# A change to a kernel

A Trainium2 kernel in raw Bass. Each change is traced through the code before it is run; then its result is given, and at the end why.

## The inputs

From the reference program:

~~~python
kernel_name = 'mk_conv_seq_d2_conv_nchw96_r2_13c71b'
~~~

The reference program's inputs, by name, type and shape:

~~~text
x: float32 [16, 48, 32, 32]
L0_conv_fc1_w: float32 [48, 48]
L0_conv_fc1_b: float32 [48]
L0_conv_fc1_s: float32 [48]
L0_conv_fc1_t: float32 [48]
L0_conv_ew: float32 [96, 96]
L0_conv_eb: float32 [96]
L0_conv_es: float32 [96]
L0_conv_et: float32 [96]
L0_conv_fc2_w: float32 [48, 96]
L0_conv_fc2_b: float32 [48]
L0_conv_fc2_s: float32 [48]
L0_conv_fc2_t: float32 [48]
L1_conv_w_f: float32 [192, 96, 3, 3]
L1_conv_b_f: float32 [192]
L1_conv_w_b: float32 [192, 96, 3, 3]
L1_conv_b_b: float32 [192]
L1_conv_w_proj: float32 [48, 96]
L1_conv_gamma: float32 [48]
L1_conv_beta: float32 [48]
~~~

## The kernel

This version passes the check below. Parts that the changes do not touch are left out, as marked.

~~~python
from contextlib import ExitStack
import concourse.bass as bass
from concourse import mybir
F32 = mybir.dt.float32
F32R = mybir.dt.float32r
U16 = mybir.dt.uint16
ALU = mybir.AluOpType
ACT = mybir.ActivationFunctionType
AX_X = mybir.AxisListType.X
P = 128
B, C, H, W = 16, 48, 32, 32
O = 2 * C
WS = 8
NODES = WS * WS
K = 9
PAIRS = B // 2
WROWS = H // WS
GROUPS = WROWS * PAIRS
WIN = 2 * (W // WS)
GN = WIN * NODES
HG = GN // 2
CHUNK = 512
CHUNKS = GROUPS * HG // CHUNK
HALF = 64
TOP = HALF + C
E9 = NODES * K
SLOT = (W + 1) * B + 2
TAPS = 3
BX = B // 2
NX = BX * W
EPS = 1e-5
LOWEST = -3.0e38
def split(t):
    return t.rearrange("p (h n) -> p h n", h=2)
def build(nc, xs, xrow, w1, ones_sel, col1, jcol, wedge, edge_scale, edge_shift, ident9, w2, col2,
          wl, wp, gb, comb, out):
    yf_d = nc.dram_tensor("yf_d", [C, GROUPS, 2, HG], F32, kind="Internal").ap()
    yhi_d = nc.dram_tensor("yhi_d", [C, GROUPS, 2, HG], F32, kind="Internal").ap()
    ylo_d = nc.dram_tensor("ylo_d", [C, GROUPS, 2, HG], F32, kind="Internal").ap()
    nr_d = nc.dram_tensor("nr_d", [3, CHUNKS, 2, 2, HG], F32, kind="Internal").ap()
    idx_d = nc.dram_tensor("idx_d", [GROUPS, WIN, NODES, K], U16, kind="Internal").ap()
    x1_d = nc.dram_tensor("x1_d", [H, C, B, W], F32, kind="Internal").ap()
    hist_d = nc.dram_tensor("hist_d", [H, 2, C, B, W], F32, kind="Internal").ap()
    with ExitStack() as ctx:
        def sem(name):
            return ctx.enter_context(nc.semaphore(name))
        def sb_in(stack):
            return lambda name, shape, dt: stack.enter_context(nc.sbuf_tensor(name, shape, dt))
        sb = sb_in(ctx)
        xh_hi = sb("xh_hi", [P, H, SLOT], F32R)
# ... lines 51 to 93 left out
            x1 = a("x1", [P, 2, GN], F32)
        with ExitStack() as s2:
            a = sb_in(s2)
            wl_raw = a("wl_raw", [P, 2, 2, TAPS, TOP], F32)
            wl_hi = a("wl_hi", [P, 2, 2, TAPS, TOP], F32R)
            wl_lo = a("wl_lo", [P, 2, 2, TAPS, TOP], F32R)
            ti = a("ti", [P, 2, NX], F32)
            tf = a("tf", [P, 2, NX], F32)
            tg = a("tg", [P, 2, NX], F32)
            to = a("to", [P, 2, NX], F32)
            cu = a("cu", [P, 2, NX], F32)
            cv = a("cv", [P, 2, NX], F32)
            c2 = a("c2", [P, 2, NX], F32)
            tc = a("tc", [P, 2, NX], F32)
            h2 = a("h2", [C, 2, 2, NX], F32)
        with ExitStack() as s3:
            a = sb_in(s3)
            wp_sb = a("wp_sb", [O, HALF], F32)
            gb_sb = a("gb_sb", [P, 2], F32)
            comb_sb = a("comb_sb", [P, 2, P], F32)
            hp = a("hp", [O, 2, 2, B * W], F32)
            y_sb = a("y_sb", [P, H // 2, B * W], F32)
            bst = a("bst", [P, H // 2, 6], F32)
            mv = a("mv", [P, 2], F32)
            st = a("st", [P, 8], F32)
            x1r = a("x1r", [P, 2, B * W], F32)
            act_y = a("act_y", [P, 2, B * W], F32)
            fin = a("fin", [P, 2, B * W], F32)
        pz = ctx.enter_context(nc.psum_tensor("pz", [P, 4, 512], F32))
        ps = [ctx.enter_context(nc.psum_tensor(f"ps{i}", [P, 512], F32)) for i in range(4)]
        p_fc1 = ps[0:2]
        p_nrm = ps[2]
        p_keys = ps[0]
        p_ab = ps[1:3]
        p_fc2 = ps[3]
        p_comb = ps[2]
        names = """pool_passed dve_passed consts0 x_in0 x_in1 fc1_done y_ready y_sq_ready nrm_done y_hi_ready y_split
            y_stored0 y_stored1 nrm_ready norm_parts nrows_ready nrows_stored t1_ready zeros_set
            consts1 edge_parts edge_w y_loaded0 y_loaded1 x_loaded0 x_loaded1 xres_loaded0 xres_loaded1
            ab_mm ab_copied ab_hi_ready ab_split xn_ready keys_done topk_done topk_parts idx_stored0
            idx_stored1 idx_here0 idx_here1 onehots z_done gelus maxed fc2_done z2_ready x1_ready
            x1_stored0 x1_stored1 x1_sum x1_hi own_set
            wl_loaded wl_scaled wl_split scan_init gates tanhs cells cell_parts tanh_c h2_ready h_hi
            h_lo hist0 hist1
            consts2 wp_ready hp_loaded0 hp_loaded1 y_mm y_kept y_stats fold comb_mm stat x1r0 x1r1
            relus summed out0 out1""".split()
        S = {n: sem(n) for n in names}
        block = ctx.enter_context(nc.Block())
        def reg(v, lo, n):
            return slice(v + lo, v + lo + n) if isinstance(v, int) else bass.ds(v + lo, n)
        def later(v, n=1):
            return not isinstance(v, int) or v >= n
        def nth(j, b, k):
            return j * 2 + (b + k), (b + k) % 2, j + (b + k) // 2
        def exists(g):
            return not isinstance(g, int) or 0 <= g < GROUPS
        def turns(engine, turn):
            for b in range(2):
                turn(0, b)
            with engine.Fori(1, GROUPS // 2 - 2) as j:
                for b in range(2):
                    turn(j, b)
            for j in (GROUPS // 2 - 2, GROUPS // 2 - 1):
                for b in range(2):
                    turn(j, b)
        def passed(engine, name):
            engine.sem_inc(S[name], 1)
        def one_row(t, i):
            return t[:, reg(i, 0, 1)].rearrange("p o n -> p (o n)")
        def h_rows(t, row, x):
            at = (W + 1) * BX * x + 1
            return t[0:C, reg(row, 0, 1), at:at + (W + 1) * BX] \
                .rearrange("p o (b w) -> p (o b) w", w=W + 1)[:, :, 0:W]
        @block.sync
        def _(sp):
            sp.dma_start(w1_sb[:], w1).then_inc(S["consts0"], 16)
            sp.dma_start(sel_sb[:], ones_sel).then_inc(S["consts0"], 16)
            sp.dma_start(col1_sb[:], col1).then_inc(S["consts0"], 16)
            def load_x(c, b):
                sp.dma_start(x_in[:, b], xs[:, reg(c, 0, 1)].rearrange("p o n -> p (o n)")) \
                    .then_inc(S[f"x_in{b}"], 16)
            def store_y(c, b, src, dst):
                for h in range(2):
                    sp.dma_start(dst[:, reg(c * 2, 0, 2), h],
                                 split(src[HALF * h:HALF * h + C, b].bitcast(F32))).then_inc(S[f"y_stored{b}"], 16)
            load_x(0, 0)
            load_x(1, 1)
            with sp.Fori(0, CHUNKS // 2 - 1) as j:
                for b in range(2):
                    sp.wait_ge(S["y_split"], j * 2 + b + 1)
                    store_y(j * 2 + b, b, y0, yf_d)
                    store_y(j * 2 + b, b, y0_hi, yhi_d)
                    store_y(j * 2 + b, b, y0_lo, ylo_d)
                    sp.wait_ge(S["fc1_done"], j * 2 + b + 1)
                    load_x(j * 2 + 2 + b, b)
            for b in range(2):
                c = CHUNKS - 2 + b
                sp.wait_ge(S["y_split"], c + 1)
                store_y(c, b, y0, yf_d)
                store_y(c, b, y0_hi, yhi_d)
# ... lines 194 to 210 left out
            def load_y(g, b, n):
                if later(g, 2):
                    sp.wait_ge(S["ab_mm"], g * 2 - 2)
                for src, at in ((yhi_d, 0), (ylo_d, HALF)):
                    sp.dma_start(y_hl[at:at + C, b].bitcast(F32), src[:, reg(g, 0, 1)].rearrange("c o h n -> c (o h n)")) \
                        .then_inc(S[f"y_loaded{b}"], 16)
            def load_x(g, b, n):
                if later(g, 2):
                    sp.wait_ge(S["keys_done"], g - 1)
                sp.dma_start(xl[0:C, b], yf_d[:, reg(g, 0, 1)].rearrange("c o h n -> c (o h n)")) \
                    .then_inc(S[f"x_loaded{b}"], 16)
                for q, dst in ((0, side[0:C, b]), (1, xl[HALF:HALF + 1, b]), (2, xr[HALF:HALF + 1, b])):
                    src = nr_d[q, reg(n, 0, 1), :, b]
                    if q == 0:
                        src = src.to_broadcast([C, 2, HG])
                    sp.dma_start(split(dst), src).then_inc(S[f"x_loaded{b}"], 16)
            def load_xres(g, b, n):
                sp.dma_start(side[HALF:TOP, b], xrow[:, reg(g, 0, 1)].rearrange("c o n -> c (o n)")) \
                    .then_inc(S[f"xres_loaded{b}"], 16)
            def pass_idx(g, b, n):
                sp.wait_ge(S["topk_done"], g + 1)
                sp.dma_start(idx_d[reg(g, 0, 1)].rearrange("o (t s) n k -> (o s n) t k", s=2),
                             idx[:, b, :, 0:K]).then_inc(S[f"idx_stored{b}"], 16)
                sp.wait_ge(S[f"idx_stored{b}"], n * 16 + 16)
                sp.dma_start(ib[HALF * b:HALF * b + HALF],
                             idx_d[reg(g, 0, 1)].rearrange("o w n k -> o w (n k)")
                             .to_broadcast([HALF, WIN, E9])).then_inc(S[f"idx_here{b}"], 16)
            def store_x1(g, b, n):
                sp.wait_ge(S["x1_ready"], g + 1)
                wr = g // PAIRS
                p = g % PAIRS
                for h in range(2):
                    dst = x1_d[reg(wr * WS, 0, WS), :, reg(p, h * PAIRS, 1)]
                    sp.dma_start(dst.rearrange("r c o w -> c (r o) w"),
                                 x1[HALF:TOP, b].rearrange("c (h r w) -> c h r w", h=2, w=W)[:, h]) \
                        .then_inc(S[f"x1_stored{b}"], 16)
# ... lines 247 to 255 left out
            def turn(j, b):
                for k, stage in ((2, load_y), (2, pass_idx), (4, load_x), (-1, store_x1), (1, load_xres)):
                    if exists(nth(j, b, k)[0]):
                        stage(*nth(j, b, k))
            turns(sp, turn)
            store_x1(GROUPS - 1, 1, GROUPS // 2 - 1)
            for b in range(2):
                sp.wait_ge(S[f"x1_stored{b}"], 32 * (GROUPS // 2))
            sp.dma_start(wl_raw[:], wl).then_inc(S["wl_loaded"], 16)
            def store_h(s, x):
                sp.wait_ge(S["h2_ready"], s * 4 + (2 * x + 2))
                for d, row in ((0, s), (1, s * -1 + (H - 1))):
                    dst = hist_d[reg(row, 0, 1), d, :, BX * x:BX * x + BX].rearrange("o c b w -> (o c) (b w)")
                    sp.dma_start(dst, h2[:, x, d]).then_inc(S[f"hist{x}"], 16)
            with sp.Fori(0, H) as s:
                for x in range(2):
                    store_h(s, x)
            for x in range(2):
                sp.wait_ge(S[f"hist{x}"], 32 * H)
            sp.dma_start(wp_sb[:], wp).then_inc(S["consts2"], 16)
            sp.dma_start(gb_sb[:], gb).then_inc(S["consts2"], 16)
            sp.dma_start(comb_sb[:], comb).then_inc(S["consts2"], 16)
            def load_h(i, b):
                for q in range(2):
                    sp.dma_start(hp[:, b, q], hist_d[reg(i, 16 * q, 1)].rearrange("o d c b w -> (o d c) (b w)")) \
                        .then_inc(S[f"hp_loaded{b}"], 16)
            def load_x1r(i, b):
                for q in range(2):
                    sp.dma_start(x1r[HALF * q:HALF * q + C, b],
                                 x1_d[reg(i, 16 * q, 1)].rearrange("o c b w -> (o c) (b w)")) \
                        .then_inc(S[f"x1r{b}"], 16)
            load_h(0, 0)
            load_h(1, 1)
            load_x1r(0, 0)
            load_x1r(1, 1)
            with sp.Fori(0, 7) as j:
                for b in range(2):
                    sp.wait_ge(S["y_mm"], j * 2 + b + 1)
                    load_h(j * 2 + b + 2, b)
            def store_out(i, b):
                sp.wait_ge(S["summed"], i + 1)
                for q in range(2):
                    sp.dma_start(out[reg(i, 16 * q, 1)].rearrange("o c b w -> (o c) (b w)"),
                                 fin[HALF * q:HALF * q + C, b]).then_inc(S[f"out{b}"], 16)
            with sp.Fori(0, 7) as j:
                for b in range(2):
                    store_out(j * 2 + b, b)
                    load_x1r(j * 2 + b + 2, b)
            for b in range(2):
                store_out(14 + b, b)
            for b in range(2):
                sp.wait_ge(S[f"out{b}"], 32 * 8)
        @block.tensor
        def _(pe):
            pe.wait_ge(S["consts0"], 48)
            def norms(c, b):
                pe.wait_ge(S["y_sq_ready"], c + 1)
                pe.matmul(p_nrm[0:2 * CHUNKS, :], sel_sb[:, c], y0_sq[:, b],
                          start=(c == 0), stop=(c == CHUNKS - 1)).then_inc(S["nrm_done"], 1)
            for c in range(CHUNKS):
                b = c % 2
                pe.wait_ge(S[f"x_in{b}"], 16 * (c // 2 + 1))
                if c >= 2:
                    pe.wait_ge(S["y_sq_ready"], c - 1)
                pe.matmul(p_fc1[b][:, :], w1_sb[:, :], x_in[:, b], start=True, stop=True) \
                    .then_inc(S["fc1_done"], 1)
                if c >= 1:
                    norms(c - 1, 1 - b)
# ... lines 324 to 326 left out
            def keys(g, b, n):
                pe.wait_ge(S["xn_ready"], g + 1)
                if later(g):
                    pe.wait_ge(S["topk_parts"], g * 3 - 1)
                for w in range(WIN):
                    lo, at = NODES * w, NODES * (w // 2)
                    mm = pe.matmul(p_keys[HALF * (w % 2):HALF * (w % 2) + HALF, at:at + NODES],
                                   xl[0:HALF + 1, b, lo:lo + NODES], xr[0:HALF + 1, b, lo:lo + NODES],
                                   start=True, stop=True)
                mm.then_inc(S["keys_done"], 1)
            def edges(g, b, n):
                pe.wait_ge(S[f"y_loaded{b}"], n * 32 + 32)
                for k in range(2):
                    if later(g):
                        pe.wait_ge(S["ab_copied"], g * 2 + (k - 1))
                    for q in range(2):
                        at = 2 * NODES * (2 * k + q)
                        lhs = y_hl[:, b, at:at + 2 * NODES]
                        o = p_ab[k][:, 2 * O * q:2 * O * q + 2 * O]
                        pe.matmul(o, lhs, we_hi[:].rearrange("p a o -> p (a o)"), start=True, stop=False)
                        mm = pe.matmul(o, lhs, we_lo[:].rearrange("p a o -> p (a o)"), start=False, stop=True)
                    mm.then_inc(S["ab_mm"], 1)
# ... lines 349 to 362 left out
            def fc2(g, b, n):
                pe.wait_ge(S["maxed"], g * 4 + 4)
                if later(g):
                    pe.wait_ge(S["z2_ready"], g)
                pe.matmul(p_fc2[HALF:TOP, :], w2_sb[:, :], hmax[:, b], start=True, stop=True) \
                    .then_inc(S["fc2_done"], 1)
            def turn(j, b):
                def gathers(*which):
                    for k, q in which:
                        g, buf, _ = nth(j, b, k)
                        if exists(g):
                            gather(g, q, buf)
# ... lines 375 to 389 left out
            pe.wait_ge(S["x1_ready"], GROUPS)
            pe.wait_ge(S["wl_split"], 2)
            pe.wait_ge(S["scan_init"], 6)
            def step(s, x):
                if later(s):
                    pe.wait_ge(S["h_hi"], s * 4 + (2 * x - 2))
                for m in range(2):
                    if later(s):
                        pe.wait_ge(S["tanhs"], s * 16 + (8 * x + 4 * m - 12))
                    for d in range(2):
                        row = s if d == 0 else s * -1 + (H - 1)
                        o = pz[0:TOP, 2 * x + m, NX * d:NX * d + NX]
                        n = 0
                        for src, wgt in ((xh_hi, wl_hi), (xh_hi, wl_lo), (xh_lo, wl_hi)):
                            if n == 6 and m == 0 and d == 0 and later(s):
                                pe.wait_ge(S["h_lo"], s * 4 + (2 * x - 2))
                            for t in range(TAPS):
                                at = (W + 1) * BX * x + t
                                rhs = src[0:TOP, reg(row, 0, 1), at:at + (W + 1) * BX] \
                                    .rearrange("p o (b w) -> p (o b) w", w=W + 1)[:, :, 0:W]
                                mm = pe.matmul(o, wgt[0:TOP, d, m, t], rhs, start=(n == 0), stop=(n == 8))
                                n += 1
                    mm.then_inc(S["gates"], 1)
            for x in range(2):
                step(0, x)
            with pe.Fori(1, H) as s:
                for x in range(2):
                    step(s, x)
            pe.wait_ge(S["wp_ready"], 1)
            pe.wait_ge(S["tanhs"], 16 * H)
            def project(i, b, n):
                pe.wait_ge(S[f"hp_loaded{b}"], n * 32 + 32)
                if later(n):
                    pe.wait_ge(S["y_kept"], i - 1)
                for q in range(2):
                    mm = pe.matmul(ps[b][HALF * q:HALF * q + HALF, :], wp_sb[:, :], hp[:, b, q],
                                   start=True, stop=True)
                mm.then_inc(S["y_mm"], 1)
            project(0, 0, 0)
            project(1, 1, 0)
            with pe.Fori(1, H // 4) as j:
                for b in range(2):
                    project(j * 2 + b, b, j)
            pe.wait_ge(S["fold"], 1)
            for q in range(2):
                mm = pe.matmul(p_comb[:, 4 * q:4 * q + 2], comb_sb[:, q], mv[:, :], start=True, stop=True)
            mm.then_inc(S["comb_mm"], 1)
        @block.scalar
        def _(act):
            act.wait_ge(S["t1_ready"], 2)
            for c in range(CHUNKS):
                b = c % 2
                act.wait_ge(S["fc1_done"], c + 1)
                if c >= 2:
                    act.wait_ge(S[f"y_stored{b}"], 96 * (c // 2))
                    act.wait_ge(S["nrm_done"], c - 1)
                    act.wait_ge(S["y_split"], c - 1)
                act.activation(y0[:, b], p_fc1[b][:, :], ACT.Identity, bias=t1[:, 1:2], scale=col1_sb[:, 1:2]) \
                    .then_inc(S["y_ready"], 1)
                act.activation(y0_sq[:, b], p_fc1[b][:, :], ACT.Square, bias=t1[:, 1:2], scale=col1_sb[:, 1:2]) \
                    .then_inc(S["y_sq_ready"], 1)
            act.wait_ge(S["nrm_done"], CHUNKS)
            act.activation(nrm[:], p_nrm[0:2 * CHUNKS, :], ACT.Sqrt).then_inc(S["nrm_ready"], 1)
            act.wait_ge(S["edge_w"], 2)
            act.wait_ge(S["nrows_stored"], 48)
            def copy_ab(g):
                for k in range(2):
                    act.wait_ge(S["ab_mm"], g * 2 + (k + 1))
                    if k == 0 and later(g):
                        act.wait_ge(S["ab_split"], g)
                    bank = p_ab[k][:, 0:4 * O].rearrange("p (q a o) -> p q a o", q=2, a=2)
                    to_windows = ab[:, 4 * k:4 * k + 4].rearrange("p (q s) o -> p q s o", s=2)
                    for s in range(2):
                        rows = slice(HALF * s, HALF * s + HALF)
                        act.activation(to_windows[0:HALF, :, s], bank[rows, :, 1], ACT.Copy)
                        ins = act.activation(to_windows[HALF:P, :, s], bank[rows, :, 0], ACT.Copy)
                    ins.then_inc(S["ab_copied"], 1)
            def gelu(g, q):
                for s in range(2):
                    act.wait_ge(S["z_done"], g * 8 + (2 * q + s + 1))
                    if q >= 2 or later(g):
                        act.wait_ge(S["maxed"], g * 4 + (q - 1))
                    act.activation(gel[:, q % 2, s].rearrange("p (h n) -> p h n", h=2),
                                   pz[0:O, 2 * s:2 * s + 2, 0:E9 // 2], ACT.Gelu).then_inc(S["gelus"], 1)
            def fc2_out(g):
                act.wait_ge(S["fc2_done"], g + 1)
                if later(g):
                    act.wait_ge(S["x1_ready"], g)
                act.activation(z2[HALF:TOP], p_fc2[HALF:TOP, :], ACT.Identity, bias=t2[HALF:TOP, 1:2],
                               scale=col2_sb[HALF:TOP, 1:2]).then_inc(S["z2_ready"], 1)
            def turn(j, b):
                if exists(nth(j, b, 1)[0]):
                    copy_ab(nth(j, b, 1)[0])
                if exists(nth(j, b, -1)[0]):
                    fc2_out(nth(j, b, -1)[0])
                for k, q in ((0, 2), (0, 3), (1, 0), (1, 1)):
                    if exists(nth(j, b, k)[0]):
                        gelu(nth(j, b, k)[0], q)
# ... lines 488 to 490 left out
            turns(act, turn)
            fc2_out(GROUPS - 1)
            act.wait_ge(S["scan_init"], 6)
            def step(s, x, last=False):
                for m, (low, high) in enumerate(((ti, tf), (tg, to))):
                    for d in range(2):
                        if d == 0:
                            act.wait_ge(S["gates"], s * 4 + (2 * x + m + 1))
                        if d == 0 and later(s):
                            if m == 0:
                                act.wait_ge(S["cell_parts"], s * 2 + (x - 1))
                            else:
                                act.wait_ge(S["h2_ready"], s * 4 + (2 * x - 2))
                        for dst, at in ((low, 0), (high, HALF)):
                            act.activation(dst[HALF * d:HALF * d + C, x],
                                           pz[at:at + C, 2 * x + m, NX * d:NX * d + NX], ACT.Tanh) \
                                .then_inc(S["tanhs"], 1)
                act.wait_ge(S["cells"], s * 2 + (x + 1))
                act.activation(tc[0:TOP, x], c2[0:TOP, x], ACT.Tanh, scale=0.5).then_inc(S["tanh_c"], 1)
                if last:
                    return
                for d, row in ((0, s + 1), (1, s * -1 + (H - 2))):
                    act.wait_ge(S["h2_ready"], s * 4 + (2 * x + d + 1))
                    act.activation(h_rows(xh_hi, row, x), h2[:, x, d].rearrange("p (b w) -> p b w", w=W),
                                   ACT.Copy).then_inc(S["h_hi"], 1)
            for x in range(2):
                step(0, x)
            with act.Fori(1, H - 1) as s:
                for x in range(2):
                    step(s, x)
            for x in range(2):
                step(H - 1, x, last=True)
            for x in range(2):
                act.wait_ge(S[f"hist{x}"], 32 * H)
            def keep(i, b):
                act.wait_ge(S["y_mm"], i + 1)
                act.activation(one_row(y_sb, i), ps[b][:, :], ACT.Copy).then_inc(S["y_kept"], 1)
            with act.Fori(0, H // 4) as j:
                for b in range(2):
                    keep(j * 2 + b, b)
            act.wait_ge(S["stat"], 3)
            act.activation(st[:, 3:4], st[:, 2:3], ACT.Sqrt).then_inc(S["stat"], 1)
            act.wait_ge(S["stat"], 8)
            def relu(i, b):
                act.activation(act_y[:, b], one_row(y_sb, i), ACT.Relu, bias=st[:, 7:8], scale=st[:, 5:6]) \
                    .then_inc(S["relus"], 1)
            relu(0, 0)
            relu(1, 1)
            with act.Fori(1, H // 4) as j:
                for b in range(2):
                    act.wait_ge(S["summed"], j * 2 + b - 1)
                    relu(j * 2 + b, b)
        @block.gpsimd
        def _(pool):
            for t in (xh_hi, xh_lo):
                pool.memset(t[:].bitcast(F32), 0.0).then_inc(S["zeros_set"], 1)
            pool.wait_ge(S["zeros_set"], 2)
            pool.memset(xh_hi[32:HALF].bitcast(F32), 1.0).then_inc(S["zeros_set"], 1)
            pool.wait_ge(S["zeros_set"], 3)
            pool.memset(xh_hi[32:C].bitcast(F32), 0.0).then_inc(S["zeros_set"], 1)
            pool.wait_ge(S["nrows_stored"], 48)
            for b in range(2):
# ... lines 553 to 558 left out
            def unit(g, b, n):
                pool.wait_ge(S[f"x_loaded{b}"], n * 64 + 64)
                pool.tensor_tensor(xr[0:C, b], xl[0:C, b], side[0:C, b], ALU.mult).then_inc(S["xn_ready"], 1)
# ... lines 562 to 584 left out
                def rows(t, h):
                    return t[HALF:TOP, reg(wr * WS, 0, WS), reg(p * (W + 1), h * PAIRS * (W + 1) + 1, W)]
                def part(t, h):
                    return t.rearrange("c (h r w) -> c h r w", h=2, w=W)[:, h]
# ... lines 589 to 598 left out
            def turn(j, b):
                for k, stage in ((3, unit), (1, split_ab), (-1, residual)):
                    if exists(nth(j, b, k)[0]):
                        stage(*nth(j, b, k))
# ... lines 603 to 610 left out
        def _(dve):
            dve.wait_ge(S["consts0"], 48)
            dve.tensor_tensor(t1[:, 0:1], col1_sb[:, 0:1], col1_sb[:, 1:2], ALU.mult).then_inc(S["t1_ready"], 1)
            dve.wait_ge(S["t1_ready"], 1)
            dve.tensor_tensor(t1[:, 1:2], t1[:, 0:1], col1_sb[:, 2:3], ALU.add).then_inc(S["t1_ready"], 1)
            for c in range(CHUNKS):
                b = c % 2
                dve.wait_ge(S["y_ready"], c + 1)
                if c >= 2:
                    dve.wait_ge(S[f"y_stored{b}"], 96 * (c // 2))
                dve.tensor_copy(y0_hi[:, b], y0[:, b]).then_inc(S["y_hi_ready"], 1)
                dve.wait_ge(S["y_hi_ready"], c + 1)
                dve.tensor_tensor(y0_lo[:, b], y0[:, b], y0_hi[:, b].bitcast(F32), ALU.subtract) \
                    .then_inc(S["y_split"], 1)
            dve.wait_ge(S["nrm_ready"], 1)
            dve.tensor_scalar(nmax[:], nrm[:], 1e-12, None, ALU.max).then_inc(S["norm_parts"], 1)
# ... lines 627 to 632 left out
            EP = S["edge_parts"]
# ... lines 634 to 649 left out
            TP = S["topk_parts"]
            keys_of = [p_keys[:, NODES * t:NODES * t + NODES] for t in range(4)]
            def topk(g, b, n, part):
# ... lines 653 to 663 left out
                for t in range(4):
# ... lines 665 to 669 left out
                    else:
                        ins = dve.max_index(idx[:, b, t, 8:16], val8[:, t, 8:16], keys2[:, t])
                ins.then_inc(S["topk_done"] if part == 3 else TP, 1)
            def one_hot(g, b, n, q):
                if q == 0:
                    dve.wait_ge(S[f"idx_here{b}"], n * 16 + 16)
                if q >= 2 or later(g):
                    dve.wait_ge(S["z_done"], g * 8 + (2 * q - 2))
                at = HALF * b
                dve.tensor_scalar(onehot[0:HALF, q % 2], ib[at:at + HALF, 2 * q:2 * q + 2],
                                  jcol_sb[at:at + HALF, 0:1], None, ALU.is_equal).then_inc(S["onehots"], 1)
            def maxima(g, b, n, q):
                dve.wait_ge(S["gelus"], g * 8 + (2 * q + 2))
                if q == 0 and later(g, 2):
                    dve.wait_ge(S["fc2_done"], g - 1)
                at = HG * (q // 2) + 2 * WS * (q % 2)
                dst = hmax[:, b, HG * (q // 2):HG * (q // 2) + HG] \
                    .rearrange("p (r w c) -> p w r c", r=WS, c=WS)[:, 2 * (q % 2):2 * (q % 2) + 2]
                dve.tensor_reduce(dst, gel[:, q % 2].rearrange("p w (r c k) -> p w r c k", r=WS, k=K),
                                  AX_X, ALU.max).then_inc(S["maxed"], 1)
            def turn(j, b):
                now, next_ = nth(j, b, 0), nth(j, b, 1)
                def find(part):
                    if exists(nth(j, b, 2)[0]):
                        topk(*nth(j, b, 2), part)
# ... lines 695 to 717 left out
            dve.wait_ge(S["zeros_set"], 4)
            for t in (ti, tf, tg, to, c2, tc):
                dve.memset(t[:], 0.0).then_inc(S["scan_init"], 1)
            dve.wait_ge(S["wl_loaded"], 16)
            n = 0
            for aps in ([wl_raw[:, d, 0] for d in range(2)],
                        [wl_raw[:, d, 1, :, HALF:TOP] for d in range(2)],
                        [wl_raw[0:C, d] for d in range(2)]):
                for part in aps:
                    dve.tensor_scalar(part, part, 0.5, None, ALU.mult).then_inc(S["wl_scaled"], 1)
                    n += 1
                dve.wait_ge(S["wl_scaled"], n)
            dve.tensor_copy(wl_hi[:], wl_raw[:]).then_inc(S["wl_split"], 1)
            dve.wait_ge(S["wl_split"], 1)
            dve.tensor_tensor(wl_lo[:], wl_raw[:], wl_hi[:].bitcast(F32), ALU.subtract) \
                .then_inc(S["wl_split"], 1)
            dve.wait_ge(S["scan_init"], 6)
            def step(s, x, last=False):
                dve.wait_ge(S["tanhs"], s * 16 + (8 * x + 4))
                if later(s):
                    dve.wait_ge(S["cells"], s * 2 + (x - 1))
                dve.scalar_tensor_tensor(cu[0:TOP, x], tf[0:TOP, x], 1.0, c2[0:TOP, x], ALU.add, ALU.mult)
                dve.wait_ge(S["tanhs"], s * 16 + (8 * x + 7))
                dve.scalar_tensor_tensor(cv[0:TOP, x], ti[0:TOP, x], 1.0, tg[0:TOP, x], ALU.add, ALU.mult) \
                    .then_inc(S["cell_parts"], 1)
                dve.wait_ge(S["cell_parts"], s * 2 + (x + 1))
                dve.scalar_tensor_tensor(c2[0:TOP, x], cu[0:TOP, x], 0.5, cv[0:TOP, x], ALU.mult, ALU.add) \
                    .then_inc(S["cells"], 1)
                dve.wait_ge(S["tanh_c"], s * 2 + (x + 1))
                if later(s):
                    dve.wait_ge(S[f"hist{x}"], s * 32)
                for d in range(2):
                    at = HALF * d
                    dve.scalar_tensor_tensor(h2[:, x, d], to[at:at + C, x], 1.0, tc[at:at + C, x],
                                             ALU.add, ALU.mult).then_inc(S["h2_ready"], 1)
                if last:
                    return
                for d, row in ((0, s + 1), (1, s * -1 + (H - 2))):
                    dve.wait_ge(S["h_hi"], s * 4 + (2 * x + d + 1))
                    dve.tensor_tensor(h_rows(xh_lo, row, x), h2[:, x, d].rearrange("p (b w) -> p b w", w=W),
                                      h_rows(xh_hi, row, x).bitcast(F32), ALU.subtract).then_inc(S["h_lo"], 1)
            for x in range(2):
                step(0, x)
            with dve.Fori(1, H - 1) as s:
                for x in range(2):
                    step(s, x)
            for x in range(2):
                step(H - 1, x, last=True)
            dve.wait_ge(S["consts2"], 48)
            dve.tensor_scalar(wp_sb[:], wp_sb[:], 0.5, None, ALU.mult).then_inc(S["wp_ready"], 1)
            def stats(i, b):
                dve.wait_ge(S["y_kept"], i + 1)
                dve.bn_stats(one_row(bst, i), one_row(y_sb, i)).then_inc(S["y_stats"], 1)
            with dve.Fori(0, H // 4) as j:
                for b in range(2):
                    stats(j * 2 + b, b)
            dve.wait_ge(S["y_stats"], H // 2)
            dve.bn_aggr(mv[:, :], bst[:].rearrange("p r n -> p (r n)")).then_inc(S["fold"], 1)
            dve.wait_ge(S["comb_mm"], 1)
            ST = S["stat"]
            dve.tensor_copy(st[:, 0:1], p_comb[:, 4:5]).then_inc(ST, 1)
            dve.wait_ge(ST, 1)
            dve.scalar_tensor_tensor(st[:, 1:2], st[:, 0:1], st[:, 0:1], p_comb[:, 1:2], ALU.mult, ALU.add) \
                .then_inc(ST, 1)
            dve.wait_ge(ST, 2)
            dve.tensor_scalar(st[:, 2:3], st[:, 1:2], EPS, None, ALU.add).then_inc(ST, 1)
            dve.wait_ge(ST, 4)
            dve.reciprocal(st[:, 4:5], st[:, 3:4]).then_inc(ST, 1)
            dve.wait_ge(ST, 5)
            dve.tensor_tensor(st[:, 5:6], st[:, 4:5], gb_sb[:, 0:1], ALU.mult).then_inc(ST, 1)
            dve.wait_ge(ST, 6)
            dve.tensor_tensor(st[:, 6:7], st[:, 5:6], p_comb[:, 0:1], ALU.mult).then_inc(ST, 1)
            dve.wait_ge(ST, 7)
            dve.tensor_tensor(st[:, 7:8], gb_sb[:, 1:2], st[:, 6:7], ALU.subtract).then_inc(ST, 1)
            def add(i, b, n):
                dve.wait_ge(S["relus"], i + 1)
                dve.wait_ge(S[f"x1r{b}"], n * 32 + 32)
                if later(n):
                    dve.wait_ge(S[f"out{b}"], n * 32)
                for h in range(2):
                    at = HALF * h
                    ins = dve.tensor_tensor(fin[at:at + C, b], act_y[at:at + C, b], x1r[at:at + C, b], ALU.add)
                ins.then_inc(S["summed"], 1)
            for b in range(2):
                add(b, b, 0)
# ... lines 803 to 805 left out
def kernel(**inputs):
# ... lines 807 to 811 left out
    def halves(cols):
        t = z((P, cols.shape[1]), np.float32)
        t[0:C] = t[HALF:TOP] = cols
        return t
# ... lines 816 to 845 left out
    wp = z((O, HALF), np.float32)
    wp[:, 0:C] = f["L1_conv_w_proj"].T
    gb = halves(np.stack([f["L1_conv_gamma"], f["L1_conv_beta"]], 1))
    comb = z((P, 2, P), np.float32)
# ... lines 850 to 859 left out
    aps = {k: nc.dram_tensor(k, v.shape, F32, kind="ExternalInput").ap()
           for k, v in arrays.items()}
    out = nc.dram_tensor("out", (H, C, B, W), F32, kind="ExternalOutput").ap()
# ... lines 863 to 866 left out
~~~

## The check

Each version is built for the chip and then run in the instruction-level simulator with its race detector on. The run must end, and the outputs must be finite and agree with the reference within bounds. A version can fail by a data race, a semaphore race, a deadlock, NaN or inf, wrong values, a read of memory that it has not written, or a refusal by the build. The simulator fills memory that was never written with NaN and refuses most reads of bytes that still belong to an earlier tile.

## Change 1, to the kernel above

~~~diff
--- before.py
+++ after.py
@@ -94,9 +94,14 @@
             x1 = a("x1", [P, 2, GN], F32)
         with ExitStack() as s2:
             a = sb_in(s2)
-            wl_raw = a("wl_raw", [P, 2, 2, TAPS, TOP], F32)
             wl_hi = a("wl_hi", [P, 2, 2, TAPS, TOP], F32R)
             wl_lo = a("wl_lo", [P, 2, 2, TAPS, TOP], F32R)
+            wp_sb = a("wp_sb", [O, HALF], F32)
+            gb_sb = a("gb_sb", [P, 2], F32)
+            comb_sb = a("comb_sb", [P, 2, P], F32)
+            bst = a("bst", [P, H // 2, 6], F32)
+            mv = a("mv", [P, 2], F32)
+            st = a("st", [P, 8], F32)
             ti = a("ti", [P, 2, NX], F32)
             tf = a("tf", [P, 2, NX], F32)
             tg = a("tg", [P, 2, NX], F32)
@@ -106,16 +111,14 @@
             c2 = a("c2", [P, 2, NX], F32)
             tc = a("tc", [P, 2, NX], F32)
             h2 = a("h2", [C, 2, 2, NX], F32)
+            hp = a("hp", [O, 2, 2, B * W], F32)
+            with ExitStack() as s2w:
+                wl_raw = sb_in(s2w)("wl_raw", [P, 2, 2, TAPS, TOP], F32)
+            y_sb = a("y_sb", [P, H // 2, B * W], F32)
         with ExitStack() as s3:
             a = sb_in(s3)
-            wp_sb = a("wp_sb", [O, HALF], F32)
-            gb_sb = a("gb_sb", [P, 2], F32)
-            comb_sb = a("comb_sb", [P, 2, P], F32)
-            hp = a("hp", [O, 2, 2, B * W], F32)
-            y_sb = a("y_sb", [P, H // 2, B * W], F32)
-            bst = a("bst", [P, H // 2, 6], F32)
-            mv = a("mv", [P, 2], F32)
-            st = a("st", [P, 8], F32)
+            wl_room = a("wl_room", [P, 2, 2, 2, TAPS, TOP], F32)
+            small_room = a("small_room", [P, HALF + 2 + 2 * P + 6 * H // 2 + 2 + 8], F32)
             x1r = a("x1r", [P, 2, B * W], F32)
             act_y = a("act_y", [P, 2, B * W], F32)
             fin = a("fin", [P, 2, B * W], F32)
@@ -133,9 +136,9 @@
             ab_mm ab_copied ab_hi_ready ab_split xn_ready keys_done topk_done topk_parts idx_stored0
             idx_stored1 idx_here0 idx_here1 onehots z_done gelus maxed fc2_done z2_ready x1_ready
             x1_stored0 x1_stored1 x1_sum x1_hi own_set
-            wl_loaded wl_scaled wl_split scan_init gates tanhs cells cell_parts tanh_c h2_ready h_hi
+            wl_loaded wl_scaled wl_split scan_init gates tanh_if tanh_go cells cell_parts tanh_c h2_ready h_hi
             h_lo hist0 hist1
-            consts2 wp_ready hp_loaded0 hp_loaded1 y_mm y_kept y_stats fold comb_mm stat x1r0 x1r1
+            consts2 wp_ready x1r_room hp_loaded0 hp_loaded1 y_mm y_kept y_stats fold comb_mm stat x1r0 x1r1
             relus summed out0 out1""".split()
         S = {n: sem(n) for n in names}
         block = ctx.enter_context(nc.Block())
@@ -262,49 +265,61 @@
             for b in range(2):
                 sp.wait_ge(S[f"x1_stored{b}"], 32 * (GROUPS // 2))
             sp.dma_start(wl_raw[:], wl).then_inc(S["wl_loaded"], 16)
+            sp.dma_start(wp_sb[:], wp).then_inc(S["consts2"], 16)
+            sp.dma_start(gb_sb[:], gb).then_inc(S["consts2"], 16)
+            sp.dma_start(comb_sb[:], comb).then_inc(S["consts2"], 16)
             def store_h(s, x):
                 sp.wait_ge(S["h2_ready"], s * 4 + (2 * x + 2))
                 for d, row in ((0, s), (1, s * -1 + (H - 1))):
                     dst = hist_d[reg(row, 0, 1), d, :, BX * x:BX * x + BX].rearrange("o c b w -> (o c) (b w)")
                     sp.dma_start(dst, h2[:, x, d]).then_inc(S[f"hist{x}"], 16)
-            with sp.Fori(0, H) as s:
+            def load_h(s, b):
+                for x in range(2):
+                    sp.wait_ge(S[f"hist{x}"], s * 32 + 32)
+                if later(s, H // 2 + 2):
+                    sp.wait_ge(S["y_mm"], s - (H // 2 + 1))
+                for q, row in ((0, s), (1, s * -1 + (H - 1))):
+                    sp.dma_start(hp[:, b, q], hist_d[reg(row, 0, 1)].rearrange("o d c b w -> (o d c) (b w)")) \
+                        .then_inc(S[f"hp_loaded{b}"], 16)
+            def step(s, b):
                 for x in range(2):
                     store_h(s, x)
-            for x in range(2):
-                sp.wait_ge(S[f"hist{x}"], 32 * H)
-            sp.dma_start(wp_sb[:], wp).then_inc(S["consts2"], 16)
-            sp.dma_start(gb_sb[:], gb).then_inc(S["consts2"], 16)
-            sp.dma_start(comb_sb[:], comb).then_inc(S["consts2"], 16)
-            def load_h(i, b):
-                for q in range(2):
-                    sp.dma_start(hp[:, b, q], hist_d[reg(i, 16 * q, 1)].rearrange("o d c b w -> (o d c) (b w)")) \
-                        .then_inc(S[f"hp_loaded{b}"], 16)
+                if later(s, H // 2 + 1):
+                    load_h(s - 1, 1 - b)
+            step(0, 0)
+            with sp.Fori(0, H // 4) as j:
+                for b in range(2):
+                    for x in range(2):
+                        store_h(j * 2 + (1 + b), x)
+            step(17, 1)
+            with sp.Fori(0, H // 4 - 2) as j:
+                for b in range(2):
+                    step(j * 2 + (18 + b), b)
+            step(30, 0)
+            step(31, 1)
+            load_h(31, 1)
+            sp.wait_ge(S["y_mm"], H // 2)
+            sp.wait_ge(S["x1r_room"], 1)
             def load_x1r(i, b):
-                for q in range(2):
+                for q, row in ((0, i + H // 2), (1, i * -1 + (H // 2 - 1))):
                     sp.dma_start(x1r[HALF * q:HALF * q + C, b],
-                                 x1_d[reg(i, 16 * q, 1)].rearrange("o c b w -> (o c) (b w)")) \
+                                 x1_d[reg(row, 0, 1)].rearrange("o c b w -> (o c) (b w)")) \
                         .then_inc(S[f"x1r{b}"], 16)
-            load_h(0, 0)
-            load_h(1, 1)
+            def store_out(i, b):
+                sp.wait_ge(S["summed"], i + 1)
+                for q, row in ((0, i + H // 2), (1, i * -1 + (H // 2 - 1))):
+                    sp.dma_start(out[reg(row, 0, 1)].rearrange("o c b w -> (o c) (b w)"),
+                                 fin[HALF * q:HALF * q + C, b]).then_inc(S[f"out{b}"], 16)
             load_x1r(0, 0)
             load_x1r(1, 1)
-            with sp.Fori(0, 7) as j:
-                for b in range(2):
-                    sp.wait_ge(S["y_mm"], j * 2 + b + 1)
-                    load_h(j * 2 + b + 2, b)
-            def store_out(i, b):
-                sp.wait_ge(S["summed"], i + 1)
-                for q in range(2):
-                    sp.dma_start(out[reg(i, 16 * q, 1)].rearrange("o c b w -> (o c) (b w)"),
-                                 fin[HALF * q:HALF * q + C, b]).then_inc(S[f"out{b}"], 16)
-            with sp.Fori(0, 7) as j:
+            with sp.Fori(0, H // 4 - 1) as j:
                 for b in range(2):
                     store_out(j * 2 + b, b)
                     load_x1r(j * 2 + b + 2, b)
             for b in range(2):
-                store_out(14 + b, b)
+                store_out(H // 2 - 2 + b, b)
             for b in range(2):
-                sp.wait_ge(S[f"out{b}"], 32 * 8)
+                sp.wait_ge(S[f"out{b}"], 32 * H // 4)
         @block.tensor
         def _(pe):
             pe.wait_ge(S["consts0"], 48)
@@ -390,19 +405,19 @@
             pe.wait_ge(S["x1_ready"], GROUPS)
             pe.wait_ge(S["wl_split"], 2)
             pe.wait_ge(S["scan_init"], 6)
-            def step(s, x):
-                if later(s):
-                    pe.wait_ge(S["h_hi"], s * 4 + (2 * x - 2))
+            def gates(s, x):
                 for m in range(2):
                     if later(s):
-                        pe.wait_ge(S["tanhs"], s * 16 + (8 * x + 4 * m - 12))
+                        pe.wait_ge(S["tanh_go" if m else "tanh_if"], s * 8 + (4 * x - 4))
                     for d in range(2):
+                        if m == 0 and later(s):
+                            pe.wait_ge(S["h_hi"], s * 4 + (2 * x + d - 3))
                         row = s if d == 0 else s * -1 + (H - 1)
                         o = pz[0:TOP, 2 * x + m, NX * d:NX * d + NX]
                         n = 0
                         for src, wgt in ((xh_hi, wl_hi), (xh_hi, wl_lo), (xh_lo, wl_hi)):
-                            if n == 6 and m == 0 and d == 0 and later(s):
-                                pe.wait_ge(S["h_lo"], s * 4 + (2 * x - 2))
+                            if n == 6 and m == 0 and later(s):
+                                pe.wait_ge(S["h_lo"], s * 4 + (2 * x + d - 3))
                             for t in range(TAPS):
                                 at = (W + 1) * BX * x + t
                                 rhs = src[0:TOP, reg(row, 0, 1), at:at + (W + 1) * BX] \
@@ -410,26 +425,37 @@
                                 mm = pe.matmul(o, wgt[0:TOP, d, m, t], rhs, start=(n == 0), stop=(n == 8))
                                 n += 1
                     mm.then_inc(S["gates"], 1)
-            for x in range(2):
-                step(0, x)
-            with pe.Fori(1, H) as s:
-                for x in range(2):
-                    step(s, x)
-            pe.wait_ge(S["wp_ready"], 1)
-            pe.wait_ge(S["tanhs"], 16 * H)
             def project(i, b, n):
                 pe.wait_ge(S[f"hp_loaded{b}"], n * 32 + 32)
-                if later(n):
+                if later(i, 2):
                     pe.wait_ge(S["y_kept"], i - 1)
                 for q in range(2):
                     mm = pe.matmul(ps[b][HALF * q:HALF * q + HALF, :], wp_sb[:, :], hp[:, b, q],
                                    start=True, stop=True)
                 mm.then_inc(S["y_mm"], 1)
-            project(0, 0, 0)
-            project(1, 1, 0)
-            with pe.Fori(1, H // 4) as j:
-                for b in range(2):
+            def step(s, b):
+                for x in range(2):
+                    gates(s, x)
+                if later(s, H // 2 + 2):
+                    project(s - (H // 2 + 2), b, (s - (H // 2 + 2)) // 2)
+            step(0, 0)
+            with pe.Fori(0, H // 4) as j:
+                for b in range(2):
+                    for x in range(2):
+                        gates(j * 2 + (1 + b), x)
+            step(17, 1)
+            pe.wait_ge(S["wp_ready"], 1)
+            step(18, 0)
+            step(19, 1)
+            with pe.Fori(1, H // 4 - 2) as j:
+                for b in range(2):
+                    for x in range(2):
+                        gates(j * 2 + (18 + b), x)
                     project(j * 2 + b, b, j)
+            step(30, 0)
+            step(31, 1)
+            project(14, 0, 7)
+            project(15, 1, 7)
             pe.wait_ge(S["fold"], 1)
             for q in range(2):
                 mm = pe.matmul(p_comb[:, 4 * q:4 * q + 2], comb_sb[:, q], mv[:, :], start=True, stop=True)
@@ -491,43 +517,65 @@
             turns(act, turn)
             fc2_out(GROUPS - 1)
             act.wait_ge(S["scan_init"], 6)
-            def step(s, x, last=False):
-                for m, (low, high) in enumerate(((ti, tf), (tg, to))):
-                    for d in range(2):
-                        if d == 0:
-                            act.wait_ge(S["gates"], s * 4 + (2 * x + m + 1))
-                        if d == 0 and later(s):
-                            if m == 0:
-                                act.wait_ge(S["cell_parts"], s * 2 + (x - 1))
-                            else:
-                                act.wait_ge(S["h2_ready"], s * 4 + (2 * x - 2))
-                        for dst, at in ((low, 0), (high, HALF)):
-                            act.activation(dst[HALF * d:HALF * d + C, x],
-                                           pz[at:at + C, 2 * x + m, NX * d:NX * d + NX], ACT.Tanh) \
-                                .then_inc(S["tanhs"], 1)
-                act.wait_ge(S["cells"], s * 2 + (x + 1))
-                act.activation(tc[0:TOP, x], c2[0:TOP, x], ACT.Tanh, scale=0.5).then_inc(S["tanh_c"], 1)
-                if last:
-                    return
-                for d, row in ((0, s + 1), (1, s * -1 + (H - 2))):
-                    act.wait_ge(S["h2_ready"], s * 4 + (2 * x + d + 1))
-                    act.activation(h_rows(xh_hi, row, x), h2[:, x, d].rearrange("p (b w) -> p b w", w=W),
-                                   ACT.Copy).then_inc(S["h_hi"], 1)
-            for x in range(2):
-                step(0, x)
-            with act.Fori(1, H - 1) as s:
-                for x in range(2):
-                    step(s, x)
-            for x in range(2):
-                step(H - 1, x, last=True)
-            for x in range(2):
-                act.wait_ge(S[f"hist{x}"], 32 * H)
+            def tanh_gate(s, x, m, d, dst, at):
+                act.activation(dst[HALF * d:HALF * d + C, x],
+                               pz[at:at + C, 2 * x + m, NX * d:NX * d + NX], ACT.Tanh) \
+                    .then_inc(S["tanh_go" if m else "tanh_if"], 1)
+            def gate_i(s, x):
+                act.wait_ge(S["gates"], s * 4 + (2 * x + 1))
+                if later(s):
+                    act.wait_ge(S["cell_parts"], s * 2 + (x - 1))
+                for d in range(2):
+                    tanh_gate(s, x, 0, d, ti, 0)
+            def gate_f(s, x):
+                for d in range(2):
+                    tanh_gate(s, x, 0, d, tf, HALF)
+            def gates_g_o(s, x):
+                act.wait_ge(S["gates"], s * 4 + (2 * x + 2))
+                if later(s):
+                    act.wait_ge(S["h2_ready"], s * 4 + (2 * x - 2))
+                for d in range(2):
+                    tanh_gate(s, x, 1, d, tg, 0)
+                for d in range(2):
+                    tanh_gate(s, x, 1, d, to, HALF)
             def keep(i, b):
                 act.wait_ge(S["y_mm"], i + 1)
                 act.activation(one_row(y_sb, i), ps[b][:, :], ACT.Copy).then_inc(S["y_kept"], 1)
+            def step(s, b, projects=False):
+                for x in range(2):
+                    gates_g_o(s, x)
+                    act.wait_ge(S["cells"], s * 2 + (x + 1))
+                    act.activation(tc[0:TOP, x], c2[0:TOP, x], ACT.Tanh, scale=0.5).then_inc(S["tanh_c"], 1)
+                    more = x == 0 or not (isinstance(s, int) and s == H - 1)
+                    following = (s, 1) if x == 0 else (s + 1, 0)
+                    if more:
+                        gate_i(*following)
+                    for d, row in ((0, s + 1), (1, s * -1 + (H - 2))):
+                        if isinstance(s, int) and s == H - 1:
+                            break
+                        act.wait_ge(S["h2_ready"], s * 4 + (2 * x + d + 1))
+                        act.activation(h_rows(xh_hi, row, x), h2[:, x, d].rearrange("p (b w) -> p b w", w=W),
+                                       ACT.Copy).then_inc(S["h_hi"], 1)
+                    if more:
+                        gate_f(*following)
+                    if x == 0 and projects:
+                        keep(s - (H // 2 + 3), 1 - b)
+            gate_i(0, 0)
+            gate_f(0, 0)
+            step(0, 0)
             with act.Fori(0, H // 4) as j:
                 for b in range(2):
-                    keep(j * 2 + b, b)
+                    step(j * 2 + (1 + b), 1 - b)
+            step(17, 1)
+            step(18, 0)
+            step(19, 1, projects=True)
+            with act.Fori(1, H // 4 - 2) as j:
+                for b in range(2):
+                    step(j * 2 + (18 + b), b, projects=True)
+            step(30, 0, projects=True)
+            step(31, 1, projects=True)
+            for i in range(13, H // 2):
+                keep(i, i % 2)
             act.wait_ge(S["stat"], 3)
             act.activation(st[:, 3:4], st[:, 2:3], ACT.Sqrt).then_inc(S["stat"], 1)
             act.wait_ge(S["stat"], 8)
@@ -732,12 +780,12 @@
             dve.tensor_tensor(wl_lo[:], wl_raw[:], wl_hi[:].bitcast(F32), ALU.subtract) \
                 .then_inc(S["wl_split"], 1)
             dve.wait_ge(S["scan_init"], 6)
-            def step(s, x, last=False):
-                dve.wait_ge(S["tanhs"], s * 16 + (8 * x + 4))
+            def cell(s, x, last=False):
+                dve.wait_ge(S["tanh_if"], s * 8 + (4 * x + 4))
                 if later(s):
                     dve.wait_ge(S["cells"], s * 2 + (x - 1))
                 dve.scalar_tensor_tensor(cu[0:TOP, x], tf[0:TOP, x], 1.0, c2[0:TOP, x], ALU.add, ALU.mult)
-                dve.wait_ge(S["tanhs"], s * 16 + (8 * x + 7))
+                dve.wait_ge(S["tanh_go"], s * 8 + (4 * x + 2))
                 dve.scalar_tensor_tensor(cv[0:TOP, x], ti[0:TOP, x], 1.0, tg[0:TOP, x], ALU.add, ALU.mult) \
                     .then_inc(S["cell_parts"], 1)
                 dve.wait_ge(S["cell_parts"], s * 2 + (x + 1))
@@ -756,21 +804,31 @@
                     dve.wait_ge(S["h_hi"], s * 4 + (2 * x + d + 1))
                     dve.tensor_tensor(h_rows(xh_lo, row, x), h2[:, x, d].rearrange("p (b w) -> p b w", w=W),
                                       h_rows(xh_hi, row, x).bitcast(F32), ALU.subtract).then_inc(S["h_lo"], 1)
-            for x in range(2):
-                step(0, x)
-            with dve.Fori(1, H - 1) as s:
+            def stats(i):
+                dve.wait_ge(S["y_kept"], i + 1)
+                dve.bn_stats(one_row(bst, i), one_row(y_sb, i)).then_inc(S["y_stats"], 1)
+            def step(s, projects=False):
                 for x in range(2):
-                    step(s, x)
-            for x in range(2):
-                step(H - 1, x, last=True)
+                    cell(s, x, last=isinstance(s, int) and s == H - 1)
+                    if x == 1 and projects:
+                        stats(s - (H // 2 + 3))
+            step(0)
+            with dve.Fori(0, H // 4) as j:
+                for b in range(2):
+                    step(j * 2 + (1 + b))
+            step(17)
             dve.wait_ge(S["consts2"], 48)
             dve.tensor_scalar(wp_sb[:], wp_sb[:], 0.5, None, ALU.mult).then_inc(S["wp_ready"], 1)
-            def stats(i, b):
-                dve.wait_ge(S["y_kept"], i + 1)
-                dve.bn_stats(one_row(bst, i), one_row(y_sb, i)).then_inc(S["y_stats"], 1)
-            with dve.Fori(0, H // 4) as j:
-                for b in range(2):
-                    stats(j * 2 + b, b)
+            step(18)
+            step(19, projects=True)
+            with dve.Fori(1, H // 4 - 2) as j:
+                for b in range(2):
+                    step(j * 2 + (18 + b), projects=True)
+            step(30, projects=True)
+            step(31, projects=True)
+            dve.sem_inc(S["x1r_room"], 1)
+            for i in range(13, H // 2):
+                stats(i)
             dve.wait_ge(S["y_stats"], H // 2)
             dve.bn_aggr(mv[:, :], bst[:].rearrange("p r n -> p (r n)")).then_inc(S["fold"], 1)
             dve.wait_ge(S["comb_mm"], 1)
~~~

### Trace

1. The diff, in order.
 - SBUF s2: `wl_raw` moves behind `hp` into the nested stack `s2w`. The small constants, `bst`, `mv`, `st`, `hp` and `y_sb` join s2. In s3, `wl_room` and `small_room` are spacers before `x1r`, `act_y`, `fin`.
 - Semaphores: `tanhs` becomes `tanh_if` and `tanh_go`; `x1r_room` is new.
 - Sync: constants load early, `load_h` runs inside the scan, and output rows pair as i+16 and 15-i.
 - Tensor: waits per direction, `project` in the scan from step 18, banks ps[0] and ps[1].
 - Scalar: the gates split into `gate_i`, `gate_f`, `gates_g_o`; `keep` from step 19.
 - Vector: `cell` waits on the new names, `stats` from step 19, `sem_inc` of `x1r_room`.

2. Layout in 4-byte words per partition. `wl_hi` and `wl_lo` are 1344 each, 2688 together, which is `wl_room`. The small tensors are 64+2+256+96+2+8 = 428, which is `small_room` (6*H//2 = 96). So `ti` and `x1r` both start at 3116. `x1r` (1024) covers ti and tf, `act_y` covers tg and to, `fin` covers cu and cv. `y_sb` shares its start with `wl_raw`.

3. Space. s2 is 2688+428+4096+1024+2048+8192 = 18476 words = 73904 bytes. `xh_hi` is 32*530*4 = 67840 bytes; if the unprinted `xh_lo` has the same shape, the pair is 135680. The sum is 209584. The Trainium skill's SBUF page gives about 208 KiB usable, leaving about 3,200 bytes. Any further persistent tensors are in left-out lines. Stacking `wl_raw` separately would have cost 5376 more, and the overlay removes that. No printed line exceeds the limit.

4. Does `y_sb` overwrite live `wl_raw`? The last reader is the `wl_lo` subtract, raising `wl_split` to 2. PE waits `wl_split` 2 before any gate; ACT's first `keep` follows gates of step 19. Closed.

5. Early constants over s1 bytes: they are issued after `x1_stored` reaches its full count, behind the same wait as `wl_raw`. `x1_ready` GROUPS precedes it, and the printed consumers (gelu, maxima, fc2) feed that chain. The memsets of `ti` to `tc` have moved down; their ordering against s1 readers sits partly in left-out lines, so only a residual doubt remains.

6. PE gate counts. `tanh_if` gains 4 per (s, x). Reuse of bank 2x at s needs 8(s-1)+4x+4 = 8s+4x-4, as written: s=1, x=0 gives 4; s=31, x=1 gives 248. `tanh_go` is the same for bank 2x+1. `h_hi` for (s-1, x, d) is 4s+2x+d-3: s=1 gives 1 and 2 for x=0. `h_lo` matches at n==6, now for each d. Closed.

7. Can a per-direction wait expose a row shared by both directions? At step 15, d=0 writes row 16, which d=1 gates read in step 15. ACT first waits `h2_ready` for step 15, behind `tanh_c`, `cells` and `tanh_go` of both directions, hence behind both gate banks. The lo part of row 16 from step 14 was awaited by gates(15) through `h_lo`. Closed.

8. ACT reuse. `gate_i` waits `cell_parts` 2s+x-1, the cv of (s-1, x). `gate_f` has no wait but comes later on ACT; tf's reader cu precedes that cv on VectorE, whose queue the skill's PSUM page calls strict FIFO, with the `cells` chain after it. `gates_g_o` waits `h2_ready` 4s+2x-2, freeing `to` and `tc`.

9. DVE reads. cu waits 8s+4x+4, both i and f. cv waits `tanh_go` 8s+4x+2, exactly the two tg writes. Is `to` awaited before h2? Only through `tanh_c`, whose ACTIVATE follows both `to` writes on ACT. The ScalarE queue is strict FIFO and that increment is attached to a later engine instruction on it, so the forecast takes it to cover the earlier writes.

10. First trips for a cycle. ACT step 0, x=0: g/o, tc, gate_i(0,1) needing gates 3, h_hi 1 and 2, gate_f(0,1). At x=1, gate_i(1,0) needs gates 5; PE needs h_hi 1, 2 (ACT already issued these) and h_lo 1, 2, which DVE produces before cell(0,1). No cycle. At step 31, x=1 has no following gate and `h_hi` is skipped on ACT and DVE alike.

11. Projection indices. SP steps are 0, 1..16, 17, 18..29, 30, 31. Step 17 calls load_h(16,0), step 18 load_h(17,1), step 31 load_h(30,0), then load_h(31,1). From load_h(18) on, each needs `y_mm` s-17: load_h(18) waits 1, project(0). PE runs project(0) at 18, project(1) at 19, 2..11 in the loop, 12 and 13 at 30 and 31, then 14 and 15. keep(0,0) is at 19, keep(12,0) at 31, then 13..15; stats are the same.

12. Does this in-scan traffic deadlock? At s=25 PE's project(7) needs keep(5), ACT step 24, and load_h(23), SP step 24. That load needs project(5), PE step 23. ACT's keep(6) at step 25 needs project(6), PE step 24, before gates(25,0). DVE stats(6) needs that keep, issued before ACT's x=1 part. All dependencies point backwards.

13. Can the `hist` wait be met by wrong increments? load_h(s-1) waits 32s after step s stores are issued on the same semaphore. Those stores wait for `h2_ready` of step s, and DVE wrote that h2 only after `hist{x}` reached 32s. The count is complete before the new stores start. Closed.

14. History content. Row s has d=0 from step s and d=1 from step 31-s, which is earlier for s≥16; row 31-s is the mirror. Thus both loaded rows are complete, and i = s-16 gives output rows i+16 and 15-i, matching `load_x1r` and `store_out`. Values agree.

15. `x1r_room` is a sequencer increment, which the skill's PSUM page warns does not signal completion. Does it guard the last read of tf and ti? DVE already waited `cell_parts` 64 and `tanh_c` 64, beyond cv and cu. SP also waited `h2_ready` 128 and `y_mm` 16. The unfinished candidate, stats(12), reads `y_sb`, not `x1r`. Closed.

16. `act_y` over tg and to follows `stat` 8 and the h2/hist/hp/y_mm chain. `fin` over cu and cv is written by DVE after `cells`. project writes ps[b] after keep(i-2); `wp_ready` precedes project(0); `p_comb` is another bank.

17. No printed line yields a fault. The riskiest new access is the `x1r` DMA over ti/tf, closed by DVE's `cell_parts` and `tanh_c` waits ahead of `x1r_room`. Residual doubts are unseen persistent SBUF and the shifted memsets over s1. The forecast is a pass.

Verdict before the run: it passes the check (chance of passing: 80 in 100).

### Result

The version deadlocked.

~~~text
DeadlockException: Deadlock detected!
simulate(): machine quiescent with 8 timeline(s) still parked — deadlock:
  Core 0: DVE waits for ACT, ACT waits for PE, PE waits for DVE.
  The program has branches, so an instruction said to be still to come may never run.
  Core 0: DVE is stuck at I-5107 (TensorTensor, kernel.py:805): h_hi (Sem163) is 70 and must be >= 71. ACT I-3572 (Activation, kernel.py:557) would add 1, but comes 3 instructions after I-3568, where ACT is stuck; 21 more instructions would add to it.
  Core 0: ACT is stuck at I-3568 (EventSemaphore, just before kernel.py:521): gates (Sem156) is 72 and must be >= 73. PE I-2069 (Matmult, kernel.py:425) would add 1, but comes 18 instructions after I-2048, where PE is stuck; 23 more instructions would add to it.
  Core 0: PE is stuck at I-2048 (EventSemaphore, just before kernel.py:425): wp_ready (Sem168) is 0 and must be >= 1. DVE I-5111 (TensorScalarPtr, kernel.py:821) would add 1, but comes 2 instructions after I-5107, where DVE is stuck.
  Core 0: PL is stuck at I-5549 (EventSemaphore, just after kernel.py:644): barrier_Pool_Activation_PE_DVE_SP_gather (Sem96) is 0 and must be >= 4. SP I-5546 (Drain, just after kernel.py:311) would add 1, but comes 82 instructions after I-5590, where SP is stuck; 3 more instructions would add to it.
  Core 0: SP is stuck at I-5590 (FusedRegOps, just before kernel.py:275): h2_ready (Sem162) is 72 and must be >= 74. DVE I-5121 (TensorScalarPtr, kernel.py:799) would add 1, but 
~~~

## Trying a fix

The message shows a three-engine cycle. PE stands at `pe.wait_ge(S["wp_ready"], 1)` between `step(17, 1)` and `step(18, 0)`, with gates at 72. ACT, in step 17 at x=1, has reached `gate_i(*following)` for (18, 0), which needs gates 18*4+1 = 73 and precedes its h_hi copies. DVE, in cell(17, 1), needs h_hi 17*4+2+1 = 71 (value 70), and raises `wp_ready` only after `step(17)`. The change set this off by putting PE's wait ahead of the gates of step 18 while ACT looks one gate ahead. The DVE and SP lines are consequences; the SP line is cut. A repair can let gates(18, 0) run before that wait. Only project(0) needs wp_sb, so the wait belongs directly before it; no other printed wait repeats the slip.

~~~diff
--- before.py
+++ after.py
@@ -445,6 +445,8 @@
                         gates(j * 2 + (1 + b), x)
             step(17, 1)
+            for x in range(2):
+                gates(18, x)
             pe.wait_ge(S["wp_ready"], 1)
-            step(18, 0)
+            project(0, 0, 0)
             step(19, 1)
             with pe.Fori(1, H // 4 - 2) as j:
~~~

Gates 73 now comes before the wait: ACT then issues h_hi 71 and 72, DVE ends step 17 and raises `wp_ready`, and PE reaches project(0) with scaled weights. gates(18, 1) needs only h_hi and h_lo 71 and 72, which DVE produces before the scaling. Counts and space are unchanged. The new risk is what the stop hid: the first `y_sb` writes over s1 and `wl_raw`, and `x1r` over ti and tf. Their recounted waits hold, so a pass is likely. Chance of passing: 88 in 100.

The patched version failed with a data race.

~~~text
RaceCondition: Single-core race (core 0)
WRITE(st) without proper synchronization with prior op WRITE(x1r) that updates x1r0 to 16, but this WRITE only waited on x1r0 >= 0. The prior op is SDMA packets on HWDGE queue of SP (qSPDynamicHW) engines 0,1,2,3,4,5,6,7,8,9,10,11,12,13,14,15 (#641 on engine 0).
Prior Instruction I-653 :  SP DMACopy wait:S[x1r_room]>=1 out=[dt.float32@x1r_set:[[1024, 48], [1, 512]]] in=[dt.float32@x1_d_set+393216:[[512, 48], [1, 512]]] queue=qSPDynamicHW mode=Copy oob_is_err=True cce_op=AluOpType.bypass single_packet=False ant_dge_precooked=True  update:S[x1r0]+=16
Current Instruction I-5487 : DVE TensorCopy wait:S[comb_mm]>=1 out=[dt.float32@st_set:[[8, 128], [1, 1]]] in=[dt.float32@ps2_set+4:[[512, 128], [1, 1]]]  update:S[stat]++1
~~~

### A second try, on top of the first

The first fault is gone: the scan and the projections now finish, and a second fault that it hid shows. DVE's `dve.tensor_copy(st[:, 0:1], p_comb[:, 4:5])` writes bytes that SP's first `x1r` load writes too, having waited only on x1r0 >= 0. No layout should need that wait, so `st` and `x1r` overlap. The widths sum equally, 428 words, but the change stacks six tensors in s2 against one `small_room` in s3. Likely each tensor is padded on its own: `gb_sb` and `mv` hold 2 words each. With 32-byte padding the six take 440 words and `small_room` 432, so `x1r` starts on `st`. A repair must reserve the same six widths as six tensors, which matches under any padding. `wl_room` is 10752 bytes against twice 5376, even multiples already.

~~~diff
--- before.py
+++ after.py
@@ -119,5 +119,6 @@
             a = sb_in(s3)
             wl_room = a("wl_room", [P, 2, 2, 2, TAPS, TOP], F32)
-            small_room = a("small_room", [P, HALF + 2 + 2 * P + 6 * H // 2 + 2 + 8], F32)
+            for i, words in enumerate((HALF, 2, 2 * P, 6 * H // 2, 2, 8)):
+                a(f"small_room{i}", [P, words], F32)
             x1r = a("x1r", [P, 2, B * W], F32)
             act_y = a("act_y", [P, 2, B * W], F32)
~~~

Six spacers with the widths of `wp_sb`, `gb_sb`, `comb_sb`, `bst`, `mv` and `st` receive the same padding, so `x1r` starts where `ti` does and no longer touches `st`. s3 stays well below the size of s2, and no count changes. The remaining risk is the tail not yet reached: `act_y` over tg and to, `fin` over cu and cv. ACT's waits on `stat` and DVE's waits on `cell_parts` and `cells` cover those, so a pass is likely. Chance of passing: 90 in 100.

The patched version passed the check.

The run confirms both patches together; the patched version was not run on a chip. They cure both faults and give up nothing of the change. The pass shows neither the 32-byte figure nor 440 against 432 words. In the first try, "The DVE and SP lines are consequences" is false of DVE, whose wait for `h_hi` 71 is a link of the cycle; the PL and SP lines are the consequences. "Only project(0) needs wp_sb" is false: every `project` reads it, project(0) first. ACT produces `h_hi` 71 and 72 and DVE only `h_lo`; gates(18, 1) also waits for `tanh_if` and `tanh_go` 144, which are reached before the point where ACT stood. In the second try, "must reserve the same six widths as six tensors" is too strict: any spacers that put `x1r` where `ti` starts would do. In the last forecast, DVE's waits on `cells` end at 62 and its wait on `cell_parts` 64 covers the writes of cu and cv but not their last reads, so `tanh_c` 64 covers the last reads of cu and cv, both in the `c2` instruction.

## Why change 1 failed

The deciding rule comes from the code and the message: each engine takes its instructions in program order, so a wait blocks all that follows it. Before the change, PE waited for `wp_ready` after all gates, and ACT wrote `h_hi` without waiting for the next step's gates.

The second rule is about space: two stacks of tensors reach the same offset only if their sizes with padding are equal, which an equal sum of widths does not give. The race shows that `st` and `x1r` share bytes; that padding brings this about is inferred, as the messages print no offsets. Before the change, `st` and `x1r` lay in one stack, `s3`, and could not share bytes.

The Trainium skill's page on debugging hangs lists unsatisfiable semaphore waits as a cause of hangs, so a chip would hang too (not run).

The trace in hindsight. Step 16 stopped short: "`wp_ready` precedes project(0)" is true, but it treats the wait as ordering only and never asks where DVE increments it or what DVE must finish first.

Step 10 had the other half: it wrote that `gate_i(1,0)` needs gates 5, though not that ACT's `h_hi` of x=1 stands behind that wait. It then closed on step 0, where no extra PE wait stands between gate groups. Step 12's "All dependencies point backwards" is false: it was drawn from s=25 and left out PE's wait for `wp_ready`, placed between steps 17 and 18.

The second fault was missed in step 2. Its sum of 428 words is right, but "So `ti` and `x1r` both start at 3116" does not follow: it compares six tensors with one and leaves out padding. The race between `st` and `x1r` refutes it. Step 15 then checked `x1r` against ti and tf alone, and step 16 rested on the same layout for `act_y` and `fin`.

Step 17's finding of no fault therefore falls. The counts in steps 6, 11 and 13 hold on recount. The patched version keeps the spacers, with one for each small tensor.

To carry over. When a loop is pipelined so that one engine waits for the next trip's work before finishing this trip, trace every one-off wait placed between trips: its producer must not sit, in its own engine's order, behind the trip that needs that work. And when spacers line up two stacks of tensors, match them tensor by tensor or by their sizes with padding, not by the sum of their widths alone.
